# A change to a kernel

A Trainium2 kernel in raw Bass. Each change is traced through the code before it is run; then its result is given, and at the end why.

## The inputs

From the reference program:

~~~python
kernel_name = 'mk_decoder_preln_d2_seqx_r8_5553f2'
~~~

The reference program's inputs, by name, type and shape:

~~~text
x: float32 [16, 128, 128]
ctx_768: float32 [16, 128, 96]
L0_attn_w_qkv: float32 [128, 384]
L0_attn_w_out: float32 [128, 128]
L0_attn_b_out: float32 [128]
L0_xattn_Wq: float32 [128, 128]
L0_xattn_bq: float32 [128]
L0_xattn_Wk: float32 [96, 128]
L0_xattn_bk: float32 [128]
L0_xattn_Wv: float32 [96, 128]
L0_xattn_bv: float32 [128]
L0_xattn_Wo: float32 [128, 128]
L0_xattn_bo: float32 [128]
L0_ffn_Wg: float32 [128, 8]
L0_ffn_bg: float32 [8]
L0_ffn_W1: float32 [8, 128, 512]
L0_ffn_b1: float32 [8, 512]
L0_ffn_W2: float32 [8, 512, 128]
L0_ffn_b2: float32 [8, 128]
L1_attn_Wq: float32 [128, 1024]
L1_attn_Wkv: float32 [128, 2048]
L1_attn_Wo: float32 [1024, 128]
L1_xattn_Wv: float32 [64, 128]
L1_xattn_bv: float32 [64]
L1_xattn_Wt: float32 [64, 96]
L1_xattn_bt: float32 [64]
L1_ffn_w_gate: float32 [352, 128]
L1_ffn_w_up: float32 [352, 128]
L1_ffn_w_down: float32 [128, 352]
~~~

## The kernel

This version passes the check below. Parts that the changes do not touch are left out, as marked.

~~~python
from contextlib import ExitStack
import concourse.bass as bass
from concourse import mybir
F32 = mybir.dt.float32
F32R = mybir.dt.float32r
BF16 = mybir.dt.bfloat16
I32 = mybir.dt.int32
ALU = mybir.AluOpType
ACT = mybir.ActivationFunctionType
AX = mybir.AxisListType
B = 16
S = 128
D = 128
C = 96
E = 8
H = 16
HD = D // H
NG = 4
# ... lines 19 to 28 left out
def wait(eng, sem, t, per=1, plus=0):
    value = per * t + plus
    if isinstance(value, int) and value <= 0:
        return
    eng.wait_ge(sem, value)
# ... lines 34 to 42 left out
def valid(t, count):
    return not isinstance(t, int) or 0 <= t < count
def loop_staged(eng, count, step, ahead=2, behind=1, first=1):
# ... lines 46 to 74 left out
class AttentionWeights:
    def __init__(self, sb, tag, cross):
        t = lambda n, shape, dt=F32: sb(f"{tag}_{n}", shape, dt)
        self.tag, self.cross = tag, cross
        KC = C + 1 if cross else D
        self.wide_q, self.wide_k = t("wide_q", [D, NG * 128]), t("wide_k", [KC, NG * 128])
        self.wq, self.wk = t("wq", [D, D]), t("wk", [KC, D])
        self.wv, self.wo, self.bo = t("wv", [KC, D]), t("wo", [D, D]), t("bo", [S, D])
        self.side, self.sidef = t("side", [128, S], F32R), t("sidef", [128, S])
        if cross:
            self.bq, self.bqm = t("bq", [128, 1]), t("bqm", [128, 5])
        else:
            self.upper, self.upperf = t("upper", [128, NG * S], BF16), t("upperf", [128, S])
            self.identb = t("identb", [128, 128], BF16)
        self.loads = 6 + NG if cross else 7
    def load(self, eng, d, sem, part=None):
        if part in (None, 0):
            eng.dma_start(self.wide_q[:, :].rearrange("p (g c) -> p g c", g=NG), d[self.tag + "_wq"]).then_inc(sem, 16)
            eng.dma_start(self.wide_k[:, :].rearrange("p (g c) -> p g c", g=NG), d[self.tag + "_wk"]).then_inc(sem, 16)
        if part in (None, 1):
# ... lines 95 to 101 stand in the diff
        if self.cross and part in (None, 3, 4):
            for g in (0, 1) if part == 3 else (2, 3):
                eng.dma_start(self.bq[32 * g:32 * g + 32, :],
                              d[self.tag + "_bq"][g, :].rearrange("(j c a) -> j c a", c=32, a=1)[:, 0:HD, :]).then_inc(sem, 16)
    def prepare(self, nc, M, sem):
        for narrow, wide in (self.wq, self.wide_q), (self.wk, self.wide_k):
            nc.vector.tensor_copy(narrow[:, :].rearrange("p (h e) -> p h e", e=HD),
                                  wide[:, :].rearrange("p (h c) -> p h c", c=32)[:, :, 0:HD]).then_inc(sem, 1)
        if self.cross:
            nc.vector.tensor_copy(self.side[:, :], self.sidef[:, :]).then_inc(sem, 1)
            nc.vector.tensor_copy(self.bqm[:, 0:1], self.bq[:, :]).then_inc(sem, 1)
            nc.vector.tensor_scalar(self.bqm[:, 1:5], M.heads4[:, :], self.bq[:, 0:1], None, ALU.mult).then_inc(sem, 1)
def load_experts(eng, M, d, sem, part):
    if part == 0:
        for n, t in (("gate_wg", M.wg), ("gate_bg", M.bg), ("falling", M.falling)):
            eng.dma_start(t[:, :], d[n]).then_inc(sem, 16)
        eng.dma_start(M.w[:, :, B1:B1 + 4], d["b1"]).then_inc(sem, 16)
        eng.dma_start(M.w[:, :, B2:B2 + D], d["gate_b2"].rearrange("(a e) c -> a e c", a=1).broadcast_to([128, E, D])).then_inc(sem, 16)
    elif part <= E:
        eng.dma_start(M.w[:, part - 1, W1:W1 + 512], d["w1"][:, part - 1, :]).then_inc(sem, 16)
    elif part <= 2 * E:
        eng.dma_start(M.w[:, part - E - 1, W2:W2 + 512], d["w2"][:, part - E - 1, :, :].rearrange("p c d -> p (c d)")).then_inc(sem, 16)
def load_later(eng, M, d, sem, part):
    if part < 2:
        eng.dma_start(M.over_w[:, part, :].rearrange("p (u j) -> p u j", j=128), d[("over_wq", "over_wk")[part]]).then_inc(sem, 16)
    elif part == 2:
        eng.dma_start(M.over_w[:, 2, :], d["over_wv"]).then_inc(sem, 16)
    elif part == 3:
        eng.dma_start(M.over_wo[:, :, :], d["over_wo"]).then_inc(sem, 16)
    elif part == 4:
        eng.dma_start(M.over_sidef[:, :], d["over_side"]).then_inc(sem, 16)
        for n in range(4):
            eng.dma_start(M.over_rowf[2 * n:2 * n + 2, :], d["over_rows"][2 * n:2 * n + 2, 32 * n:32 * n + 32]).then_inc(sem, 16)
        eng.dma_start(M.over_rowf[8:, :], d["over_rows"][8:, 0:32]).then_inc(sem, 16)
    elif part == 5:
        eng.dma_start(M.mlp_w[:, :, :], d["mlp_w"]).then_inc(sem, 16)
    elif part == 6:
        eng.dma_start(M.mlp_wd[:, :], d["mlp_wd"]).then_inc(sem, 16)
# ... lines 140 to 144 left out
def scales_on_scalar(nc, M, act, s):
    act.wait_ge(s["variance"], 1)
    nc.scalar.activation(M.root[:, :], M.rstd[:, :, 0], ACT.Sqrt).then_inc(s["root"], 1)
def layer0_attentions(nc, M, d):
    with ExitStack() as ctx:
        sb = lambda n, shape, dt=F32: ctx.enter_context(nc.sbuf_tensor(f"l0_{n}", shape, dt))
        s = semaphores(nc, "l0", """x0 x1 x2 x3 consts weights prepared masks heads cleared floors
            stats0 aggr0 stats1 aggr1 var0 ln0 root0 square0 slope0 ready0 var1 ln1 root1 square1 slope1 ready1 xn cload front_ps front qd qxx kxx v_exp
            smax_ps maxed m_clip back_ps back mt_hi mt row st_ps probs pv rden o_norm x_done
            cross_weights cross_prepared next lt_hi lt_lo lt lrow l_ps clipped biased blank filled later""")
        N = 2 * B
# ... lines 156 to 162 stand in the diff
        back = [sb(f"back{p}", [128, 2, S]) for p in range(2)]
        mt, lt, lt_parts = sb("mt", [2 * 32, S], F32R), sb("lt", [2 * 32, S]), sb("lt_parts", [2 * 32, S], F32R)
        rden, on = sb("rden", [128, S]), sb("on", [128, S])
        stats0, stats1 = [sb(f"stats0{j}", [S, 6]) for j in range(4)], sb("stats1", [S, 6])
# ... lines 167 to 169 left out
        v_exp, x, ident, floor, row = M.v_exp, M.x, M.ident, M.floor, M.row
        top_bank = M.bank[0:4]
        score_bank = M.bank[2:6]
        floor_bank = M.bank[0], M.bank[1], M.bank[4], M.bank[5]
        TOPS = 2, 3, 0, 1
        front_bank, pv_bank = M.bank[6], M.bank[7]
        q_ps, k_ps, x_ps, c_ps = [front_bank[:, j * S:(j + 1) * S] for j in range(4)]
        mt_ps, y_ps, v_ps = pv_bank[:, 0:S], pv_bank[:, S:2 * S], pv_bank[:, 2 * S:3 * S]
        FIRST = -4
        def fronts(t):
            return min(t, N - 4) + 5
        def backs(t):
# ... lines 182 to 203 stand in the diff
                def load_input(q):
                    sp.dma_start(x[:, 4 * q:4 * q + 4, :],
                                 d["x"][4 * q:4 * q + 4].rearrange("b p d -> p b d")).then_inc(s[f"x{q}"], 16)
                load_input(0)
                M.self_weights.load(sp, d, s["weights"])
                for q in range(1, 4):
                    load_input(q)
                sp.wait_ge(s["prepared"], 4)
# ... lines 212 to 219 stand in the diff
                        sp.wait_ge(s["floors"], 2)
                    if 1 <= t < 6:
                        M.cross_weights.load(sp, d, s["cross_weights"], t - 1)
# ... lines 223 to 226 left out
                    if 2 <= t < 18:
                        sp.wait_ge(s["blank"], 4)
                        sp.dma_start(M.slots[0:E * REGION, :].rearrange("(q n p) c -> q p n c", n=8, p=S)[t - 2],
                                     M.blank[:, :].rearrange("p (a c) -> p a c", a=1).broadcast_to([S, 8, ROW])).then_inc(s["filled"], 16)
                    if t == 18:
                        sp.dma_start(M.slots[E * REGION:, :].rearrange("(n p) c -> p n c", n=2),
                                     M.blank[:, :].rearrange("p (a c) -> p a c", a=1).broadcast_to([S, 2, ROW])).then_inc(s["filled"], 16)
# ... lines 234 to 237 left out
            def _(pool):
                def clear(ap):
                    return nc.gpsimd.memset(ap, 0.0)
                def make_patterns():
                    clear(M.head_ones[:, :]).then_inc(s["cleared"], 1)
                    for p in range(4):
                        clear(v_exp[p][:, :, :]).then_inc(s["cleared"], 1)
# ... lines 245 to 254 left out
                def normalise(t):
                    wait(pool, s["front_ps"], fronts(t - 5))
                    wait(pool, s["ready1"], (t - B) // 4, plus=1)
                    nc.gpsimd.tensor_scalar(xn[:, :], x[:, t - B, :], mv[:, t, 0:1], rstd[:, t:t + 1],
                                            ALU.subtract, ALU.mult).then_inc(s["xn"], 1)
                def add_bias(t):
                    pool.wait_ge(s["xn"], t + 1)
                    nc.gpsimd.tensor_tensor(x[:, t % B, :], x[:, t % B, :], weights(t).bo[:, :], ALU.add).then_inc(s["biased"], 1)
                def split_keys(t):
                    wait(pool, s["front"], fronts(t - 3))
                    wait(pool, s["smax_ps"], t, per=NG, plus=-NG)
                    nc.gpsimd.tensor_tensor(kxx[t % 2][:, :, :],
                                            front[(t - 3) % 4][:, 1, :].rearrange("p (a k) -> p a k", a=1).broadcast_to([128, 4, S]),
                                            M.heads4[:, :].rearrange("p (j a) -> p j a", a=1).broadcast_to([128, 4, S]),
                                            ALU.mult).then_inc(s["kxx"], 1)
                def low_parts(t):
# ... lines 271 to 273 left out
                    wait(pool, s["kxx"], min(t + 2, N))
                    wait(pool, s["mt_hi"], u, plus=1)
                    nc.gpsimd.tensor_tensor(mt[32:MT, :], back[(t - 1) % 2][32:MT, 0, :], mt[32:MT, :].bitcast(F32), ALU.subtract).then_inc(s["mt"], 1)
                    wait(pool, s["lt_hi"], u, plus=1)
                    nc.gpsimd.tensor_tensor(lt_parts[32:MT, :], lt[32:MT, :], lt_parts[32:MT, :].bitcast(F32), ALU.subtract).then_inc(s["lt_lo"], 1)
# ... lines 279 to 289 left out
                for t in range(FIRST, N + 1):
                    if t == -2:
                        make_blank()
                    if valid(t, N) and cross(t):
                        wait(pool, s["lt_lo"], min(t - B + 1, B))
                    if valid(t + 4, N):
                        if cross(t + 4):
                            normalise(t + 4)
                        else:
                            pool.wait_ge(s["weights"], 16 * M.self_weights.loads)
# ... lines 300 to 302 left out
                    if valid(t + 1, N) and cross(t + 1):
# ... lines 304 to 307 left out
                    if t in (2, 5):
                        clear(floor[t % 2][:, :].bitcast(F32)).then_inc(s["floors"], 1)
            @block.tensor
            def _(pe):
                def front_part(t):
                    wait(pe, s["front"], fronts(t - 1))
                    mm = None
                    if valid(t + 3, N):
                        f, w = front[(t - 1) % 4], weights(t + 3)
                        nc.tensor.matmul(q_ps, w.wq[:, :], f[:, 2, :], start=True, stop=True)
                        mm = nc.tensor.matmul(k_ps, w.wk[:, :], f[0:C + 1, 3, :] if cross(t + 3) else f[:, 2, :], start=True, stop=True)
                    if valid(t + 4, N):
                        wait(pe, s["xn"], t, plus=5)
# ... lines 321 to 327 stand in the diff
                    wait(pe, s["v_exp"], min(t + 3, N))
                    wait(pe, s["o_norm"], t)
                    if valid(t + 1, N):
                        if cross(t + 1):
                            wait(pe, s["m_clip"], t + 2 - B)
                        else:
                            wait(pe, s["maxed"], t, per=NG, plus=2 * NG)
                        mm = nc.tensor.transpose(mt_ps, m[:, :], ident[:, :])
                    if valid(t - 1, N):
                        mm = nc.tensor.matmul(y_ps, on[:, :], weights(t - 1).wo[:, :], start=True, stop=True)
                    mm.then_inc(s["back_ps"], 1)
                def maxima(t):
                    p = t % 2
                    wait(pe, s["maxed"], t, per=NG)
                    wait(pe, s["probs"], t - 2, per=NG, plus=2)
                    if cross(t - 2):
                        wait(pe, s["clipped"], t - 2 - B, per=NG, plus=2)
                    if not cross(t):
                        for g in range(NG):
                            nc.tensor.matmul(top_bank[g][:, :], M.self_weights.identb[:, :], M.self_weights.upper[:, :],
                                             start=True, stop=False, skip_group_check=True)
                    wait(pe, s["kxx"], t, plus=1)
                    if cross(t):
                        wait(pe, s["qd"], t - B, plus=1)
                    q = qd[p] if cross(t) else front[(t - 3) % 4][:, 0, :]
                    for g in TOPS:
                        r = slice(32 * g, 32 * g + 32)
                        nc.tensor.matmul(top_bank[g][:, :], q[r, :], kxx[p][r, :, :].rearrange("p j k -> p (j k)"), start=cross(t), stop=True,
                                         skip_group_check=True).then_inc(s["smax_ps"], 1)
                def scores(t):
                    wait(pe, s["qxx"], t, per=4, plus=4)
                    wait(pe, s["maxed"], min(t + 1, N - 1), per=NG, plus=2)
                    wait(pe, s["probs"], t, per=NG)
                    if cross(t):
                        wait(pe, s["clipped"], t - B, per=NG)
                    k = front[(t - 3) % 4][:, 1, :]
                    for g in range(NG):
# ... lines 365 to 382 stand in the diff
                    if valid(t + 3, N):
                        wait(pe, s["v_exp"], t, plus=3)
                        f = front[(t - 1) % 4]
                        mm = nc.tensor.matmul(v_ps, f[0:C + 1, 3, :] if cross(t + 3) else f[:, 2, :], weights(t + 3).wv[:, :], start=True, stop=True)
                    if valid(t, N):
                        if cross(t):
                            wait(pe, s["clipped"], t - B, per=NG, plus=NG)
                        else:
                            wait(pe, s["probs"], t, per=NG, plus=NG)
                        for part in range(2):
                            for j in range(4):
                                for g in range(NG):
                                    w = v_exp[t % 4][:, 4 * g + j, :] if part == 0 else M.head_ones[:, 32 * j:32 * j + 32]
                                    mm = nc.tensor.matmul(pv_bank[32 * g:32 * g + 32, part * S:(part + 1) * S], w,
                                                          probs[t % 2][:, g, j * S:(j + 1) * S], start=(j == 0), stop=(j == 3))
                    mm.then_inc(s["pv"], 1)
                pe.wait_ge(s["consts"], 32)
# ... lines 400 to 406 stand in the diff
                        pe.wait_ge(s["heads"], 5)
                    if t == B - 4:
                        pe.wait_ge(s["cross_prepared"], 5)
                        pe.wait_ge(s["floors"], 2)
                    if valid(t, N):
# ... lines 412 to 420 stand in the diff
                        maxima(t + 2)
                    if -3 <= t < N:
                        values(t)
            @block.scalar
            def _(act):
                def front_part(t):
                    wait(act, s["front_ps"], fronts(t))
                    wait(act, s["st_ps"], t - 1, per=NG, plus=NG)
                    wait(act, s["kxx"], t)
                    last = 2 if not valid(t + 4, N) else 4 if cross(t + 4) else 3
                    j = slice(0 if valid(t + 3, N) else 2, last)
                    nc.scalar.activation(front[t % 4][:, j, :], front_bank[:, :].rearrange("p (j s) -> p j s", j=4)[:, j, :],
                                         ACT.Copy).then_inc(s["front"], 1)
                def split_queries(t):
                    f = front[(t - 3) % 4]
                    wait(act, s["front"], fronts(t - 3))
                    if cross(t):
                        wait(act, s["smax_ps"], t, per=NG, plus=-NG)
                        nc.scalar.activation(qd[t % 2][:, :], f[:, 0, :], ACT.Identity, bias=weights(t).bqm[:, 0:1]).then_inc(s["qd"], 1)
                    for j in range(4):
                        if cross(t):
                            nc.scalar.activation(qxx[t % 4][:, j, :], f[:, 0, :], ACT.Identity, bias=weights(t).bqm[:, 1 + j:2 + j],
                                                 scale=M.heads4[:, j:j + 1]).then_inc(s["qxx"], 1)
                        else:
                            nc.scalar.activation(qxx[t % 4][:, j, :], f[:, 0, :], ACT.Copy, scale=M.heads4[:, j:j + 1]).then_inc(s["qxx"], 1)
                def exps(t, groups):
                    wait(act, s["pv"], sums(t - 2))
                    for g in groups:
                        wait(act, s["st_ps"], t, per=NG, plus=g + 1)
                        nc.scalar.activation(probs[t % 2][:, g, :], score_bank[g][:, :], ACT.Exp, scale=SCALE0).then_inc(s["probs"], 1)
                def back_part(t):
                    wait(act, s["back_ps"], backs(t))
                    wait(act, s["x_done"], t - 2)
                    if t >= 1:
                        if cross(t - 1):
                            wait(act, s["mt"], t - B)
                        else:
                            wait(act, s["row"], t, per=16)
                    j = slice(0 if valid(t + 1, N) else 1, 2 if valid(t - 1, N) else 1)
                    nc.scalar.activation(back[t % 2][:, j, :], pv_bank[:, 0:2 * S].rearrange("p (j s) -> p j s", j=2)[:, j, :],
                                         ACT.Copy).then_inc(s["back"], 1)
                def high_parts(t):
                    u = t - B
# ... lines 464 to 475 stand in the diff
                    wait(act, s[f"var{k}"], g, plus=1)
                    nc.scalar.activation(log[:, r], var[:, r], ACT.Ln).then_inc(s[f"ln{k}"], 1)
                    wait(act, s[f"ln{k}"], g, plus=k)
                    nc.scalar.activation(root[:, r], log[:, r], ACT.Exp, scale=-0.5).then_inc(s[f"root{k}"], 1)
                def prepare_row(p):
                    nc.scalar.activation(row[p][:, :].rearrange("p (h q) -> p h q", h=H),
                                         ident[:, :].rearrange("p (a q) -> p a q", a=1).broadcast_to([S, H, S]),
                                         ACT.Copy, scale=-BIG).then_inc(s["prepared"], 1)
                act.dma_start(ident[:, :], d["ident"]).then_inc(s["consts"], 16)
# ... lines 485 to 488 left out
                act.wait_ge(s["var0"], 1)
                nc.scalar.activation(root[:, 0:4], var[:, 0:4], ACT.Sqrt).then_inc(s["root0"], 1)
                nc.scalar.activation(W.identb[:, :], ident[:, :], ACT.Copy).then_inc(s["prepared"], 1)
                for t in range(FIRST, N + 1):
                    if t == -2:
                        act.wait_ge(s["heads"], 4)
                    if valid(t, N):
                        exps(t, range(NG))
                    if t >= -1:
                        back_part(t)
                    if valid(t + 1, N) and cross(t + 1):
# ... lines 500 to 502 left out
                    if t == -4:
                        act.wait_ge(s["weights"], 16 * W.loads)
# ... lines 505 to 507 left out
                        nc.scalar.activation(W.side[:, :], W.sidef[:, :], ACT.Copy).then_inc(s["prepared"], 1)
# ... lines 509 to 519 left out
            def _(dve):
                def input_statistics(g):
                    dve.wait_ge(s[f"x{g}"], 16)
                    for j in range(4):
                        wait(dve, s["aggr0"], 4 * g + j - 3)
                        nc.vector.bn_stats(stats0[j][:, :], x[:, 4 * g + j, :]).then_inc(s["stats0"], 1)
                    for j in range(4):
                        wait(dve, s["stats0"], 4 * g + j, plus=1)
                        nc.vector.bn_aggr(mv[:, 4 * g + j, :], stats0[j][:, :]).then_inc(s["aggr0"], 1)
                    dve.wait_ge(s["aggr0"], 4 * g + 4)
# ... lines 530 to 541 left out
                def statistics(t):
                    wait(dve, s["x_done"], t, plus=1)
                    wait(dve, s["aggr1"], t)
                    nc.vector.bn_stats(stats1[:, :], x[:, t % B, :]).then_inc(s["stats1"], 1)
                def moments(t):
                    wait(dve, s["stats1"], t, plus=1)
                    to = M.mv[:, t - B, :] if cross(t) else mv[:, t + B, :]
                    nc.vector.bn_aggr(to, stats1[:, :]).then_inc(s["aggr1"], 1)
                def normalise(t):
                    wait(dve, s["front_ps"], fronts(t - 5))
                    wait(dve, s["ready0"], t // 4, plus=1)
                    nc.vector.tensor_scalar(xn[:, :], x[:, t, :], mv[:, t, 0:1], rstd[:, t:t + 1],
                                            ALU.subtract, ALU.mult).then_inc(s["xn"], 1)
                def expand_values(t):
                    wait(dve, s["pv"], sums(t - 3))
                    o = diagonal(v_exp[t % 4][:, :, :].rearrange("p (g j) c -> p g (j c)", j=4))
                    nc.vector.tensor_copy(o, v_ps.rearrange("p (g j c) -> p g j c", g=4, j=4)).then_inc(s["v_exp"], 1)
                low_too = bass.AP(m, 0, [[128, S], [32, 2], [1, H]])
                def top(t, n):
                    g = TOPS[n]
                    mx = m_raw if cross(t) else m
                    wait(dve, s["smax_ps"], t, per=NG, plus=n + 1)
                    nc.vector.tensor_reduce(mx[:, 4 * g:4 * g + 4], top_bank[g][:, :].rearrange("p (j k) -> p j k", j=4),
                                            AX.X, ALU.max, negate=True).then_inc(s["maxed"], 1)
                def clip_top(t):
                    wait(dve, s["maxed"], t, per=NG, plus=NG)
                    wait(dve, s["back_ps"], backs(t - 2))
                    twice = m_raw[:, :].rearrange("p (a h) -> p a h", a=1).broadcast_to([S, 2, H])
                    nc.vector.tensor_scalar(low_too, twice, CLAMP / SCALE0, -CLAMP / SCALE0,
                                            ALU.min, ALU.max).then_inc(s["m_clip"], 1)
                def clip(t):
                    u = t - B
                    for g in range(NG):
                        wait(dve, s["probs"], t, per=NG, plus=g + 1)
                        wait(dve, s["l_ps"], u, per=NG, plus=g + 1)
                        nc.vector.scalar_tensor_tensor(probs[t % 2][:, g, :], probs[t % 2][:, g, :], 1.0, floor_bank[g][:, :],
                                                       ALU.min, ALU.max).then_inc(s["clipped"], 1)
                def finish(t):
                    wait(dve, s["pv"], sums(t))
                    nc.vector.reciprocal(rden[:, :], pv_bank[:, S:2 * S]).then_inc(s["rden"], 1)
                def weighted(t):
                    wait(dve, s["rden"], t, plus=1)
# ... lines 584 to 591 stand in the diff
                for t in range(FIRST, N + 1):
                    b, c = valid(t - 1, N), valid(t + 2, N)
                    if b:
                        finish(t - 1)
# ... lines 596 to 603 left out
                    if valid(t, N) and cross(t):
                        clip(t)
                    if t == -4:
                        dve.wait_ge(s["weights"], 16 * M.self_weights.loads)
                        M.self_weights.prepare(nc, M, s["masks"])
# ... lines 609 to 614 left out
                    if c:
                        if cross(t + 2):
# ... lines 617 to 624 left out
                    if t in (4, 8, 12, 16):
                        wait(dve, s["aggr1"], t)
# ... lines 627 to 637 left out
                dve.wait_ge(s["aggr1"], N)
    return s
def sparse_experts(nc, M, d):
    with ExitStack() as ctx:
        sb = lambda n, shape, dt=F32: ctx.enter_context(nc.sbuf_tensor(f"moe_{n}", shape, dt))
        s = semaphores(nc, "moe", """variance root rstd upper before xn xt_ps xt logit_ps shifted exps mask rank_ps ready counts consts
# ... lines 644 to 649 left out
        upperf, before, all_ones = sb("upperf", [S, S]), sb("before", [S, S], BF16), sb("all_ones", [S, S], BF16)
# ... lines 651 to 657 left out
        more, nb, cb = sb("more", [S, E, 8]), sb("nb", [S, E]), sb("cb", [S, E])
        passed, which, first = sb("passed", [S, JP, E - 1]), sb("which", [S, JP]), sb("first", [S, JP])
# ... lines 660 to 679 left out
        stats, xn = [sb(f"stats{n}", [S, 6]) for n in range(4)], [[sb(f"xn{n}{j}", [S, D]) for j in range(4)] for n in range(2)]
# ... lines 681 to 691 left out
        with nc.Block() as block:
            @block.sync
            def _(sp):
# ... lines 695 to 711 left out
                sp.dma_start(ctx_rows, d["ctx"].rearrange("b p c -> p b c")).then_inc(s["ctx_load"], 16)
# ... lines 713 to 733 left out
            def _(pe):
                def turn_rows(q):
                    wait(pe, s["xt"], q, plus=-1)
                    for j in range(4):
                        wait(pe, s["xn"], q, per=4, plus=j + 1)
# ... lines 739 to 768 left out
                def project_context(q):
                    wait(pe, s["ctx"], q, plus=1)
# ... lines 771 to 826 left out
                nc.tensor.transpose(csum_bank[0:B, S:2 * S], cinv[:, :], M.ident[:, :]).then_inc(s["cturn_ps"], 1)
# ... lines 828 to 848 left out
            def _(act):
# ... lines 850 to 872 left out
                for q in range(NB):
# ... lines 874 to 878 left out
                    if q > 0:
                        nc.scalar.activation(M.over_hi[:, q - 1, :], M.over_w[:, q - 1, :], ACT.Copy).then_inc(s["high"], 1)
# ... lines 881 to 931 left out
            def _(pool):
# ... lines 933 to 950 left out
                for q in range(NB):
                    pool.wait_ge(s[f"first{q}"], 16)
                    pool.wait_ge(s[f"second{q}"], 16)
                    tiles = [both[k][:, 4 * q:4 * q + 4, :] for k in range(2)]
# ... lines 955 to 957 left out
            def _(dve):
# ... lines 959 to 1064 left out
                def add(q):
                    tiles = M.x[:, 4 * q:4 * q + 4, :]
# ... lines 1067 to 1082 left out
                def low(q):
# ... lines 1084 to 1104 left out
                    V.tensor_tensor(M.over_lo[:, n, :], M.over_w[:, n, :], M.over_hi[:, n, :].bitcast(F32), ALU.subtract).then_inc(s["low"], 1)
# ... lines 1106 to 1125 left out
    M.mv, M.mv_next = M.mv_next, M.mv
def batch_attention(nc, M, d):
    with ExitStack() as ctx:
        sb = lambda n, shape, dt=F32: ctx.enter_context(nc.sbuf_tensor(f"over_{n}", shape, dt))
# ... lines 1130 to 1142 left out
        side, rows = M.head_ones[:, 0:64].bitcast(BF16), sb("rows", [128, 1, 32], BF16)
# ... lines 1144 to 1318 left out
                nc.vector.tensor_copy(side[:, :], M.over_sidef[:, :]).then_inc(s["masks"], 1)
                nc.vector.tensor_scalar(rows[:, 0, :], M.over_rowf[:, :], -BIG, None, ALU.mult).then_inc(s["masks"], 1)
# ... lines 1321 to 1340 left out
def back_block(nc, M, tag):
    with ExitStack() as ctx:
        s = semaphores(nc, tag, "y_ps x_done stats aggr mv part")
        part = [[ctx.enter_context(nc.sbuf_tensor(f"{tag}_part{p}{j}", [D, S], F32)) for j in range(4)] for p in range(2)]
        N = B // 4
        with nc.Block() as block:
# ... lines 1347 to 1363 left out
            def _(dve):
                def four(q, p):
                    wait(dve, s["y_ps"], q, plus=1)
                    tiles = M.x[:, bass.ds(4 * q, 4), :]
# ... lines 1368 to 1372 left out
    M.mv, M.mv_next = M.mv_next, M.mv
def row_statistics(nc, M, dve, s, u, n=1, mv=None):
# ... lines 1375 to 1384 left out
    to = M.mv_next if mv is None else mv
    nc.vector.tensor_copy(to[:, at, :], M.mv1[:, 0, :] if n == 1 else M.mv1[:, 0:n, :]).then_inc(s["mv"], 1)
def cosine_block(nc, M, d):
    with ExitStack() as ctx:
# ... lines 1389 to 1392 left out
        N = B // 2
        xn, xt = two("xn", [S, 2, D]), two("xt", [D, 2, S])
# ... lines 1395 to 1401 left out
        with nc.Block() as block:
# ... lines 1403 to 1477 left out
            def _(dve):
# ... lines 1479 to 1497 left out
                def add(u, p):
                    tiles = M.x[:, 2 * u:2 * u + 2, :]
# ... lines 1500 to 1520 left out
    M.mv, M.mv_next = M.mv_next, M.mv
# ... lines 1522 to 1565 left out
        self.p, self.n, self.rows = p, n, rows
# ... lines 1567 to 1569 left out
I = 352
IC = (128, 128, 96)
def mlp_block(nc, M, d, out):
    with ExitStack() as ctx:
        one = lambda n, shape: ctx.enter_context(nc.sbuf_tensor(f"mlp_{n}", shape, F32))
        two = lambda n, shape: [one(f"{n}{p}", shape) for p in range(2)]
        s = semaphores(nc, "mlp", """variance root rstd xn row_mag row_step rows row_ps xt hidden_ps silu h mag step
            hidden clear ht_ps ht y_ps x_done out w_ps weights""")
        IP = 3 * 128
        xn, xq, xt = two("xn", [S, 2, D]), two("xq", [S, 2, D]), two("xt", [D, 2, S])
# ... lines 1580 to 1585 left out
        N = B // 2
# ... lines 1587 to 1590 left out
        with nc.Block() as block:
            @block.tensor
            def _(pe):
# ... lines 1594 to 1613 left out
                def front(u, p):
# ... lines 1615 to 1634 left out
                pe.wait_ge(s["weights"], 3)
# ... lines 1636 to 1646 left out
            def _(act):
                scales_on_scalar(nc, M, act, s)
                for n, dst in enumerate((M.gate_w[:, :], M.up_w[:, :], M.down_w[:, :, :])):
                    act.wait_ge(s["w_ps"], n + 1)
                    nc.scalar.activation(dst, M.bank[n][:, 0:I if n < 2 else 3 * D], ACT.Copy).then_inc(s["weights"], 1)
                def row_magnitudes(u, p):
                    wait(act, s["row_step"], u, per=LAST, plus=4)
                    nc.scalar.activation(xtmp[:, :, :], xn[p][:, :, :], ACT.Abs, scale=ROUND).then_inc(s["row_mag"], 1)
# ... lines 1655 to 1658 left out
                def front(u, p):
# ... lines 1660 to 1685 left out
            def _(dve):
# ... lines 1687 to 1694 left out
                def quantise(u, p):
# ... lines 1696 to 1699 left out
                    if rows:
                        wait(dve, s["xn"], u, per=2, plus=6)
# ... lines 1702 to 1715 left out
                def back(u):
                    wait(dve, s["y_ps"], u, plus=1)
                    tiles = M.x[:, 2 * u:2 * u + 2, :]
                    nc.vector.tensor_tensor(tiles, tiles, y_bank[:, 0:2 * D].rearrange("p (j c) -> p j c", j=2), ALU.add).then_inc(s["x_done"], 1)
# ... lines 1720 to 1727 left out
            def _(pool):
                def normalise(u, p):
                    wait(pool, s["rows"], u, plus=-1)
                    for j in range(2):
                        t = 2 * u + j
                        nc.gpsimd.tensor_scalar(xn[p][:, j, :], M.x[:, t, :], M.mv[:, t, 0:1], M.rstd[:, t, :],
                                                ALU.subtract, ALU.mult).then_inc(s["xn"], 1)
                def rows(u, p):
                    wait(pool, s["row_step"], u, per=LAST, plus=LAST)
                    wait(pool, s["row_ps"], u, plus=-1)
                    last_step(nc, row_blocks[p]).then_inc(s["rows"], 1)
# ... lines 1739 to 1772 left out
def build(nc, d, out, stop=99):
    M = Memory()
    with ExitStack() as ctx:
        sb = lambda n, shape, dt=F32: ctx.enter_context(nc.sbuf_tensor(n, shape, dt))
        M.bank = [ctx.enter_context(nc.psum_tensor(f"bank{i}", [128, 512], F32)) for i in range(8)]
        M.x = sb("x", [S, B, D])
        M.scrap = sb("scrap", [1, 1])
        M.stats, M.mv1 = [sb(f"stats{j}", [S, 6]) for j in range(4)], sb("mv1", [S, 4, 2])
        M.mv, M.mv_next = sb("mv_a", [S, B, 2]), sb("mv_b", [S, B, 2])
        M.root, M.rstd = sb("root", [S, B]), sb("rstd", [S, B, 1])
        M.ident = sb("ident", [128, 128])
        M.signs = sb("signs", [128, 2])
        M.ones = sb("ones", [128, 128])
        M.head_ones = sb("head_ones", [128, 128])
        M.over_hi, M.over_lo = sb("over_hi", [D, 3, H * 64], F32R), sb("over_lo", [D, 3, H * 64], F32R)
        M.over_wo = sb("over_wo", [128, H // 2, D])
        M.over_sidef, M.over_rowf = sb("over_sidef", [128, S]), sb("over_rowf", [128, 32])
        M.wq_q, M.wd_q = sb("wq_q", [128, 6 * D]), sb("wd_q", [D, I])
        over = ctx.enter_context(ExitStack())
        sbo = lambda n, shape, dt=F32: over.enter_context(nc.sbuf_tensor(n, shape, dt))
        M.over_xhi, M.over_xlo = sbo("over_xhi", [D, S, B], F32R), sbo("over_xlo", [D, S, B], F32R)
        M.ke, M.ptx = sbo("ke", [128, H // 2, 2, 4 * S]), [sbo(f"ptx{p}", [S, H, S]) for p in range(2)]
        experts = ctx.enter_context(ExitStack())
        sbe = lambda n, shape, dt=F32: experts.enter_context(nc.sbuf_tensor(n, shape, dt))
        M.wg, M.bg, M.falling = sbe("wg", [D, E]), sbe("bg", [1, E]), sbe("falling", [S, E])
        M.w = sbe("w", [128, E, WIDE])
        M.over_w, M.mlp_w, M.mlp_wd = sbe("over_w", [D, 3, H * 64]), sbe("mlp_w", [128, 6, D]), sbe("mlp_wd", [D, I])
        M.slots = nc.dram_tensor("slots", (E * REGION + 2 * S, ROW), F32).ap()
        M.context_rows = nc.dram_tensor("context_rows", (HC, 4, 4 * S), F32).ap()
        M.context_inv = nc.dram_tensor("context_inv", (B, S), F32).ap()
        M.results = nc.dram_tensor("results", (2 * B * S, D), F32).ap()
        with ExitStack() as ctx0:
            sb0 = lambda n, shape, dt=F32: ctx0.enter_context(nc.sbuf_tensor(n, shape, dt))
            M.row = [t[:, :, :].rearrange("p s b -> p (s b)") for t in (M.over_xhi, M.over_xlo)]
            ke = M.ke[:, :, :, :].rearrange("p u j c -> p (u j c)")
            lent = lambda n, shape: ke[:, 512 * n:512 * n + 512].rearrange("p (j s) -> p j s", j=shape)
            M.self_weights, M.cross_weights = AttentionWeights(sb0, "self", False), AttentionWeights(sb0, "cross", True)
            M.heads4, M.copies = sb0("heads4", [128, 4]), sb0("copies", [128, 4])
# ... lines 1811 to 1817 stand in the diff
        if stop > 2:
            with ExitStack() as ctx0:
                M.xs = ctx0.enter_context(nc.sbuf_tensor("xs", [S, B, ROW], F32))
                sparse_experts(nc, M, d)
            experts.close()
        cosine = ctx.enter_context(ExitStack())
        sbc = lambda n, shape, dt=F32: cosine.enter_context(nc.sbuf_tensor(n, shape, dt))
        M.cos_tt, M.cos_inv, M.cos_wv, M.cos_bias = sbc("cos_tt", [HC, B * S]), sbc("cos_inv", [S, B * S]), sbc("cos_wv", [D, 2 * HC]), sbc("cos_bias", [2 * HC, 2])
# ... lines 1826 to 1834 left out
        if stop > 5:
            with ExitStack() as ctx0:
                sb0 = lambda n, shape, dt=F32: ctx0.enter_context(nc.sbuf_tensor(n, shape, dt))
                M.gate_w, M.up_w, M.down_w = sb0("gate_w", [D, I]), sb0("up_w", [D, I]), sb0("down_w", [128, 3, D])
# ... lines 1839 to 1853 left out
def layout(i):
    import numpy as np
    row = np.arange(128)
# ... lines 1857 to 1888 left out
    side, rows = np.zeros((128, 128), np.float32), np.zeros((128, 128), np.float32)
# ... lines 1890 to 1899 left out
~~~

## The check

Each version is built for the chip and then run in the instruction-level simulator with its race detector on. The run must end, and the outputs must be finite and agree with the reference within bounds. A version can fail by a data race, a semaphore race, a deadlock, NaN or inf, wrong values, a read of memory that it has not written, or a refusal by the build. The simulator fills memory that was never written with NaN and refuses most reads of bytes that still belong to an earlier tile.

## Change 1, to the kernel above

~~~diff
--- before.py
+++ after.py
@@ -95,7 +95,10 @@
             eng.dma_start(self.wv[:, :], d[self.tag + "_wv"]).then_inc(sem, 16)
             if not self.cross:
                 eng.dma_start(self.upperf[:, :], d["causal_upper"]).then_inc(sem, 16)
-            eng.dma_start(self.sidef[:, :], d["three_rows" if self.cross else "causal_side"]).then_inc(sem, 16)
+            side = d["causal_side"]
+            if self.cross:
+                side = d["three_rows"][0:32, :].rearrange("(g p) c -> g p c", g=1).broadcast_to([NG, 32, S])
+            eng.dma_start(self.sidef[:, :], side).then_inc(sem, 16)
         if part in (None, 2):
             eng.dma_start(self.wo[:, :], d[self.tag + "_wo"]).then_inc(sem, 16)
             eng.dma_start(self.bo[:, :], d[self.tag + "_bo"].broadcast_to([S, D])).then_inc(sem, 16)
@@ -156,7 +159,7 @@
         MT = 32 + H
         weights = lambda t: M.cross_weights if t >= B else M.self_weights
         cross = lambda t: t >= B
-        xn, cb = sb("xn", [S, D]), sb("cb", [S, 128])
+        xn, cb = sb("xn", [S, D]), [sb(f"cb{p}", [S, 128]) for p in range(2)]
         front, kxx, qxx, probs = M.front, M.kxx, M.qxx, M.probs
         qd = [sb(f"qd{p}", [128, S]) for p in range(2)]
         m, m_raw = sb("m", [S, 128]), sb("m_raw", [S, H])
@@ -182,22 +185,32 @@
             return t + 2
         def sums(t):
             return t + 4
+        def rows(t):
+            return 16 * (t + 1 + max(0, t + 1 - B))
+        def tiles(t):
+            return t[0:32 * NG:32, 0:512], t[2:32 * NG:32, 0:512]
         with nc.Block() as block:
             @block.sync
             def _(sp):
                 def load_context(t):
-                    wait(sp, s["front_ps"], fronts(t - 5))
-                    sp.dma_start(cb[:, 0:C], d["ctx"][t - B, :, :]).then_inc(s["cload"], 16)
+                    wait(sp, s["front_ps"], fronts(t - 6))
+                    sp.dma_start(cb[t % 2][:, 0:C], d["ctx"][t - B, :, :]).then_inc(s["cload"], 16)
                 def spread_rows(t):
                     p = t % 2
                     wait(sp, s["st_ps"], t, per=NG, plus=-NG)
                     if cross(t):
                         u = t - B
+                        high, low = tiles(row[p])
+                        wait(sp, s["mt_hi"], u, plus=1)
+                        sp.dma_start(high.bitcast(F32), mt[0:H, :].bitcast(F32)).then_inc(s["row"], 16)
                         wait(sp, s["mt"], u, plus=1)
-                        sp.dma_start(row[p][0:3, :].bitcast(F32), mt[0:MT, :].bitcast(F32)).then_inc(s["row"], 16)
+                        sp.dma_start(low.bitcast(F32), mt[32:MT, :].bitcast(F32)).then_inc(s["row"], 16)
+                        high, low = tiles(floor[p])
                         wait(sp, s["l_ps"], u, per=NG, plus=-NG)
+                        wait(sp, s["lt_hi"], u, plus=1)
+                        sp.dma_start(high.bitcast(F32), lt_parts[0:H, :].bitcast(F32)).then_inc(s["lrow"], 16)
                         wait(sp, s["lt_lo"], u, plus=1)
-                        sp.dma_start(floor[p][0:3, :].bitcast(F32), lt_parts[0:MT, :].bitcast(F32)).then_inc(s["lrow"], 16)
+                        sp.dma_start(low.bitcast(F32), lt_parts[32:MT, :].bitcast(F32)).then_inc(s["lrow"], 16)
                     else:
                         wait(sp, s["back"], backs(t - 1))
                         sp.dma_start(row[p][S - 1:S, :].bitcast(F32), back[(t - 1) % 2][0:H, 0, :]).then_inc(s["row"], 16)
@@ -212,8 +225,8 @@
                 for t in range(FIRST, N):
                     if t == 0:
                         sp.wait_ge(s["prepared"], 5)
-                    if valid(t + 4, N) and cross(t + 4):
-                        load_context(t + 4)
+                    if valid(t + 5, N) and cross(t + 5):
+                        load_context(t + 5)
                     if valid(t + 1, N):
                         spread_rows(t + 1)
                     if t == B - 2:
@@ -321,7 +334,7 @@
                         mm = nc.tensor.transpose(x_ps, xn[:, :], ident[:, :])
                         if cross(t + 4):
                             wait(pe, s["cload"], t + 4 - B, per=16, plus=16)
-                            mm = nc.tensor.transpose(c_ps, cb[:, :], ident[:, :])
+                            mm = nc.tensor.transpose(c_ps, cb[t % 2][:, :], ident[:, :])
                     if mm is not None:
                         mm.then_inc(s["front_ps"], 1)
                 def back_part(t):
@@ -365,18 +378,22 @@
                         r = slice(32 * g, 32 * g + 32)
                         nc.tensor.matmul(score_bank[g][:, :], k[r, :], qxx[t % 4][r, :, :].rearrange("p j q -> p (j q)"), start=True, stop=False,
                                          skip_group_check=True)
-                    wait(pe, s["row"], t, per=16, plus=16)
+                    pe.wait_ge(s["row"], rows(t))
                     for g in range(NG):
-                        nc.tensor.matmul(score_bank[g][:, :], weights(t).side[:, :], row[t % 2][:, g * 512:(g + 1) * 512],
+                        r, c = slice(0, 128), slice(512 * g, 512 * g + 512)
+                        if cross(t):
+                            r, c = slice(32 * g, 32 * g + 32), slice(0, 512)
+                        nc.tensor.matmul(score_bank[g][:, :], weights(t).side[r, :], row[t % 2][r, c],
                                          start=False, stop=True, skip_group_check=True).then_inc(s["st_ps"], 1)
                 def floors(t, groups):
                     for g in groups:
                         if g == 0:
-                            wait(pe, s["lrow"], t - B, per=16, plus=16)
+                            wait(pe, s["lrow"], t - B, per=32, plus=32)
                             wait(pe, s["maxed"], min(t + 1, N - 1), per=NG, plus=NG)
                         if g >= 2:
                             wait(pe, s["probs"], t, per=NG, plus=g + 1)
-                        nc.tensor.matmul(floor_bank[g][:, :], weights(t).side[:, :], floor[t % 2][:, g * 512:(g + 1) * 512],
+                        r = slice(32 * g, 32 * g + 32)
+                        nc.tensor.matmul(floor_bank[g][:, :], weights(t).side[r, :], floor[t % 2][r, :],
                                          start=True, stop=True).then_inc(s["l_ps"], 1)
                 def values(t):
                     wait(pe, s["back"], backs(t))
@@ -400,7 +417,7 @@
                 pe.wait_ge(s["weights"], 16 * M.self_weights.loads)
                 for t in range(FIRST, N + 1):
                     if t == -3:
-                        pe.wait_ge(s["masks"], 4)
+                        pe.wait_ge(s["masks"], 5)
                     if t == -2:
                         pe.wait_ge(s["prepared"], 4)
                     if t == 0:
@@ -412,9 +429,12 @@
                         scores(t)
                         if cross(t):
                             floors(t, (0, 1))
+                    if valid(t, N) and cross(t):
+                        front_part(t)
                     if t >= -1:
                         back_part(t)
-                    front_part(t)
+                    if not (valid(t, N) and cross(t)):
+                        front_part(t)
                     if valid(t, N) and cross(t):
                         floors(t, (2, 3))
                     if valid(t + 2, N):
@@ -464,12 +484,12 @@
                     b = back[(t - 1) % 2]
                     wait(act, s["back"], backs(t - 1))
                     if u:
-                        wait(act, s["row"], t, per=16)
+                        act.wait_ge(s["row"], rows(t - 1))
                     nc.scalar.activation(mt[0:MT, :], b[0:MT, 0, :], ACT.Copy).then_inc(s["mt_hi"], 1)
                     wait(act, s["lt_lo"], u)
                     nc.scalar.activation(lt[0:MT, :], b[0:MT, 0, :], ACT.Exp, bias=M.minus_clamp[0:MT, :], scale=SCALE0).then_inc(s["lt"], 1)
                     wait(act, s["lt"], u, plus=1)
-                    wait(act, s["lrow"], u, per=16)
+                    wait(act, s["lrow"], u, per=32)
                     nc.scalar.activation(lt_parts[0:MT, :], lt[0:MT, :], ACT.Copy).then_inc(s["lt_hi"], 1)
                 def roots(k, g):
                     r = slice(B * k + 4 * g, B * k + 4 * g + 4)
@@ -584,8 +604,9 @@
                     wait(dve, s["back_ps"], backs(t) if t else 0)
                     nc.vector.tensor_tensor(on[:, :], pv_bank[:, 0:S], rden[:, :], ALU.mult).then_inc(s["o_norm"], 1)
                 nc.vector.memset(m[:, :], 0.0).then_inc(s["masks"], 1)
-                nc.vector.memset(cb[:, C:], 1.0).then_inc(s["masks"], 1)
-                dve.wait_ge(s["masks"], 2)
+                for p in range(2):
+                    nc.vector.memset(cb[p][:, C:], 1.0).then_inc(s["masks"], 1)
+                dve.wait_ge(s["masks"], 3)
                 input_statistics(0)
                 dve.wait_ge(s["root0"], 1)
                 nc.vector.reciprocal(rstd[:, 0:4], root[:, 0:4]).then_inc(s["ready0"], 1)
@@ -1811,7 +1832,7 @@
             M.v_exp = [lent(p, H) for p in range(4)]
             M.front, M.qxx, M.kxx = [lent(4 + p, 4) for p in range(4)], [lent(8 + p, 4) for p in range(4)], [lent(12 + p, 4) for p in range(2)]
             M.probs = [t[:, :, :].rearrange("p (g j) c -> p g (j c)", g=NG) for t in M.ptx]
-            M.floor = [sb0(f"floor{p}", [128, H * S], F32R) for p in range(2)]
+            M.floor = [sb0(f"floor{p}", [128, 512], F32R) for p in range(2)]
             M.minus_clamp = sb0("minus_clamp", [128, 1])
             M.blank, M.far = sb0("blank", [S, ROW]), sb0("far", [S, 1], I32)
             give_back(nc, layer0_attentions(nc, M, d))
~~~

### Trace

1. Inventory, in diff order.
- `load`: the cross `sidef` source becomes rows 0 to 31 of `three_rows`, repeated four times.
- `cb` becomes two tiles.
- New helpers `rows(t)` and `tiles(t)`.
- `load_context`: waits `fronts(t - 6)`, writes `cb[t % 2]`, increments `cload`.
- `spread_rows`, cross branch: two DMAs each on `row` and `lrow`.
- The sync loop calls `load_context(t + 5)`.
- PE `front_part` reads `cb[t % 2]`.
- `scores` and `floors`: 32-row operands in cross trips, with new `row`/`lrow` counts.
- `masks` wait 4 to 5. Cross trips run `front_part` before `back_part`.
- `high_parts`: new counts. The memset covers both `cb` tiles.
- `M.floor` shrinks to [128, 512].

2. Side load. The source [4, 32, 128] has 16384 elements, as has `sidef[:, :]`. The kernel already pairs unequal shapes of equal count (`back[...][0:H, 0, :]` into `row[p][S - 1:S, :]`). A DMA source may repeat, and each destination element is named once. The load still makes one increment, so `loads` stands.

3. Tile layout. `t[0:32 * NG:32, 0:512]` names partitions 0, 32, 64, 96, four rows of 512, or 2048 elements. `mt[0:H, :]` is 16 x 128 = 2048. Heads 4g to 4g+3 land at partition 32g, and the low parts at 32g+2. The partition step is in the leading dim, so the rule against later dims stepping partitions is not touched. For the consumer, `side[r, :]` and `row[t % 2][r, c]` both start at 32g, a legal row tile, and each g has its own bank.

4. Rows not rewritten. Does partition 32g+1 matter? Formerly row 1 received `mt[16:32]`, zeros from `m`'s memset; now it keeps the `-BIG` identity pattern from `prepare_row`. If row 1 of `three_rows` is nonzero, the scores at query 32g+1 would be wrong. The contents of `three_rows` are in left-out lines. Keeping the low part at offset 2 fits a zero in row 1, but does not prove it. This stays open as a risk of wrong values. In `floor`, the other rows are zero from `clear(floor[t % 2]...)`.

5. `row` counts. Self trips add 16 and cross trips 32. `rows(15)` = 256; `rows(16)` = 16*(17+1) = 288 = 256+32; `rows(31)` = 16*(32+16) = 768 = 256+512. Can two trips' DMAs overlap on the semaphore? DMA 16 waits `mt_hi` >= 1, which needs `back` of trip 15, which needs PE's `back_ps` 15, issued after `scores(15)` waited for 256. Later trips: `high_parts` waits `rows(t - 1)` before `mt_hi`. The high and low DMAs of one trip may overlap, yet every waiter asks for their sum. Ordered.

6. `lrow`. `high_parts` waits 32*u before `lt_hi`, and the next high DMA waits `lt_hi` u+1. PE waits 32*(u+1), the full total through that trip. The high DMA reads `lt_parts[0:H]` while the pool writes `lt_parts[32:MT]`, which are disjoint. `mt` behaves alike. The overwrite of `floor[p]` waits `l_ps` 4u-4, so floors through trip t-2 are done. This closes.

7. `cb` reuse. `front_part(t)` turns context t+4, whose slot (t+4)%2 equals t%2. `load_context(t + 5)` waits `fronts(t - 1)`, that is `front_part(t-1)`, the last reader of slot (t+5)%2. The overwrite is safe. The column memsets are `masks` 2 and 3, and PE waits 5 = 3 + 2 from `prepare`.

8. `cload` with the deeper prefetch. Is one load landed before the next is issued?
- Sync trip 11: context 16, waits `front_ps` >= fronts(10) = 15, DMA into `cb[0]`, `cload` += 16.
- Sync trip 12: context 17, waits `front_ps` >= fronts(11) = 16, DMA into `cb[1]`, `cload` += 16.
- PE `front_part(11)` handles t+4 = 15, a self trip, so it does not touch `cload`.
- PE `front_part(12)` waits `cload` >= 16 and reads `cb[0]`.

The second DMA's gate is `front_part(11)`, which says nothing of the first DMA's landing. Sync itself never waits on `cload`. `spread_rows(12)` between them is gated by attention progress, and no printed wait in it hangs on `cload`. So contexts 16 and 17 can both be in flight.

9. Does the shared queue close that? The Trainium skill's DMA page states that completion is not FIFO per issuing engine, and that two DMAs in flight sharing one semaphore let a lower threshold pass on the later one's increments. So a lower `cload` threshold can be made of increments from both DMAs, with its `cb` tile partly stale. Before the change, the load of 17 waited fronts(12), reached only after PE had waited for `cload` 16, so each load followed the previous one's consumption. That order is gone.

10. Later trips. Context 18 (sync trip 13) waits `front_part(12)`, which proves at most 16 counts; context 17 need not have landed. PE `front_part(13)` waits 32 while 18 may be open. On cross trips the context that PE waits for and the next may both be open, through context 30 with 31 in flight. Only the last wait, 256 at `front_part(27)`, is a full total. Alternating `cb` protects the buffers but not the shared count.

11. Moved `front_part`. In cross trips it waits `front` for t-1, which ACT produced a trip earlier, and `xn` t+5 from the pool's `normalise(t+4)`, gated by `lt_lo` for trip t, from the previous pool trip. ACT's `back_part(t)` waits `back_ps`, which follows on PE. No cycle is visible, though some lines are left out. `front_part` writes bank 6 and `back_part` bank 7. At t = 28 to 31 the loop's `valid` tests still leave `mm` as None safely where nothing is issued.

12. Weighing. Steps 8 to 10 show a wait that increments of two unordered DMAs can meet, likely first at `front_part(12)` and then on nearly every cross trip. It is structural, so a race detector should report it whatever the timing. A stale read of `cb` is the same fault's data side, and wrong values from row 1 (step 4) would be seen only at the end. The forecast is a semaphore race on `cload`; the doubt is whether the detector treats DMAs of one queue as ordered.

Verdict before the run: it fails with a semaphore race (chance of passing: 17 in 100).

### Result

The version failed with a semaphore race.

~~~text
SemaphoreRace: PE (I-2048) waits for semaphore $128 l0_cload >= 80, which can be met by SP (I-168) (incremented it to 80) and also by SP (I-182) (incremented it to 96): on hardware the wait may pass after either.
~~~

## Trying a fix

Steps 8 to 10 found it: PE (I-2048) waits for `cload` >= 80 in `front_part(16)`, for context 20. SP (I-168) loads context 20 and counts to 80; SP (I-182) loads context 21 and counts to 96. Each `cb` slot needs its own count.

~~~diff
--- before.py
+++ after.py
@@ -153,5 +153,5 @@
         sb = lambda n, shape, dt=F32: ctx.enter_context(nc.sbuf_tensor(f"l0_{n}", shape, dt))
         s = semaphores(nc, "l0", """x0 x1 x2 x3 consts weights prepared masks heads cleared floors
-            stats0 aggr0 stats1 aggr1 var0 ln0 root0 square0 slope0 ready0 var1 ln1 root1 square1 slope1 ready1 xn cload front_ps front qd qxx kxx v_exp
+            stats0 aggr0 stats1 aggr1 var0 ln0 root0 square0 slope0 ready0 var1 ln1 root1 square1 slope1 ready1 xn cload0 cload1 front_ps front qd qxx kxx v_exp
             smax_ps maxed m_clip back_ps back mt_hi mt row st_ps probs pv rden o_norm x_done
             cross_weights cross_prepared next lt_hi lt_lo lt lrow l_ps clipped biased blank filled later""")
@@ -195,5 +195,5 @@
                 def load_context(t):
                     wait(sp, s["front_ps"], fronts(t - 6))
-                    sp.dma_start(cb[t % 2][:, 0:C], d["ctx"][t - B, :, :]).then_inc(s["cload"], 16)
+                    sp.dma_start(cb[t % 2][:, 0:C], d["ctx"][t - B, :, :]).then_inc(s[f"cload{t % 2}"], 16)
                 def spread_rows(t):
                     p = t % 2
@@ -334,5 +334,5 @@
                         mm = nc.tensor.transpose(x_ps, xn[:, :], ident[:, :])
                         if cross(t + 4):
-                            wait(pe, s["cload"], t + 4 - B, per=16, plus=16)
+                            wait(pe, s[f"cload{t % 2}"], (t + 4 - B) // 2, per=16, plus=16)
                             mm = nc.tensor.transpose(c_ps, cb[t % 2][:, :], ident[:, :])
                     if mm is not None:
~~~

Context c + 2 is the next load on its semaphore, and it waits `fronts(c - 4)`, reached only after PE waited for context c. Contexts 16 and 17 each ask for 16, contexts 30 and 31 for 128. The prefetch stays two deep. One more semaphore is needed, and a left-out use of `cload` would break the build. The larger doubt is step 4: if row 1 of `three_rows` is nonzero, wrong values now show. Chance of passing: 76 in 100.

The patched version passed the check.

The run confirms that splitting the count by slot removes the race, that one more semaphore fits, and that step 4's doubt about row 1 of `three_rows` brings no wrong values in the check; the patched version was not run on a chip. It cures the fault and adds no wait: the gate `fronts(t - 6)` and both `cb` tiles stay, so nothing of the change is given up.

## Why change 1 failed

The deciding rule is from the Trainium skill's DMA page: two DMAs in flight on one semaphore can meet a threshold by mixed engine increments. Before the change, the gate `fronts(t - 5)` put each load behind the PE trip that had waited for the previous context. Without that order a chip could transpose a partly stale `cb` tile; not run.

The trace in hindsight. The forecast of the change was right. Step 8 decided it, by finding that the load gate no longer implies that the previous context landed; step 9 supplied the DMA rule and the lost order.

Step 12's "first at `front_part(12)`" is not what was reported: the reported wait belongs to `front_part(16)`, context 20. The message does not show why contexts 16 and 17 were not named.

Step 4's doubt about row 1 of `three_rows` rested on left-out lines. The patched version keeps those rows and passed, so it is settled for the check. Step 11 also rested partly on left-out lines; the same pass shows no deadlock there.

To carry over. When a prefetch is deepened by adding a buffer, check that the new gate still orders each load after the wait for the previous one, or after the previous one has landed. If it does neither, and nothing else has already shown the waiting engine that the earlier DMA landed, a wait on a shared completion semaphore that counts only the earlier DMA is a race: give each slot its own semaphore, or wait only for the total of all the DMAs that can be open, as the `row` and `lrow` waits do.
